# A change to a kernel

A Trainium2 kernel in raw Bass for eight cores. Each change is traced through the code before it is run; then its result is given, and at the end why.

## The inputs

From the reference program:

~~~python
kernel_name = 'mk_prb_d1_jaxref_1024_ba21f0'
def setup_inputs(seed: int = 0):
    np.random.seed(seed)
    _w = jnp.asarray
    def _L0_attn_setup():
        import jax, jax.numpy as jnp
        import numpy as np
        D_MODEL = 1024
        N_HEADS = 16
        HEAD_DIM = D_MODEL // N_HEADS
        ROPE_BASE = 10000.0
        def _rope_tables(T, dtype=jnp.float32):
            half = HEAD_DIM // 2
            inv_freq = 1.0 / ROPE_BASE ** (jnp.arange(0, HEAD_DIM, 2, dtype=jnp.float32) / HEAD_DIM)
            t = jnp.arange(T, dtype=jnp.float32)
            freqs = jnp.einsum('i,j->ij', t, inv_freq)
            return (jnp.cos(freqs).astype(dtype), jnp.sin(freqs).astype(dtype))
        def _apply_rotary(x, cos, sin):
            B, T, H, D = x.shape
            xr = x.reshape(B, T, H, D // 2, 2)
            x0, x1 = (xr[..., 0], xr[..., 1])
            c = cos[None, :, None, :]
            s = sin[None, :, None, :]
            out = jnp.stack([x0 * c - x1 * s, x0 * s + x1 * c], axis=-1)
            return out.reshape(B, T, H, D)
        key = jax.random.key(seed)
        ks = jax.random.split(key, 5)
        x = jax.random.normal(ks[0], (4, 1024, D_MODEL), dtype=jnp.float32)
        init = 1.0 / np.sqrt(D_MODEL)
        Wq = jax.random.uniform(ks[1], (D_MODEL, D_MODEL), jnp.float32, -init, init)
        Wk = jax.random.uniform(ks[2], (D_MODEL, D_MODEL), jnp.float32, -init, init)
        Wv = jax.random.uniform(ks[3], (D_MODEL, D_MODEL), jnp.float32, -init, init)
        Wo = jax.random.uniform(ks[4], (D_MODEL, D_MODEL), jnp.float32, -init, init)
        return {'x': x, 'Wq': Wq, 'Wk': Wk, 'Wv': Wv, 'Wo': Wo}
    _L0_attn_in = _L0_attn_setup()
    def _L0_ffn_setup():
        import jax, jax.numpy as jnp
        import numpy as np
        EMB_DIM = 1024
        HIDDEN = int(2 / 3 * 4 * EMB_DIM)
        NUM_EXPERTS = 8
        TOP_K = 2
        B, S = (4, 1024)
        key = jax.random.key(seed)
        ks = jax.random.split(key, 5)
        sc = 1.0 / np.sqrt(EMB_DIM)
        sh = 1.0 / np.sqrt(HIDDEN)
        return {'x': jax.random.normal(ks[0], (B, S, EMB_DIM), dtype=jnp.float32), 'Wg': jax.random.normal(ks[1], (NUM_EXPERTS, EMB_DIM), dtype=jnp.float32) * sc, 'W1': jax.random.normal(ks[2], (NUM_EXPERTS, HIDDEN, EMB_DIM), dtype=jnp.float32) * sc, 'W2': jax.random.normal(ks[3], (NUM_EXPERTS, HIDDEN, EMB_DIM), dtype=jnp.float32) * sc, 'W3': jax.random.normal(ks[4], (NUM_EXPERTS, EMB_DIM, HIDDEN), dtype=jnp.float32) * sh}
    _L0_ffn_in = _L0_ffn_setup()
    _d = {
        "L0_attn_x": _L0_attn_in["x"],
        "L0_attn_Wq": _L0_attn_in["Wq"],
        "L0_attn_Wk": _L0_attn_in["Wk"],
        "L0_attn_Wv": _L0_attn_in["Wv"],
        "L0_attn_Wo": _L0_attn_in["Wo"],
        "L0_ffn_Wg": _L0_ffn_in["Wg"],
        "L0_ffn_W1": _L0_ffn_in["W1"],
        "L0_ffn_W2": _L0_ffn_in["W2"],
        "L0_ffn_W3": _L0_ffn_in["W3"],
    }
    _x0 = _d["L0_attn_x"]
    _d["L0_attn_x"] = jax.random.normal(jax.random.fold_in(jax.random.key(seed), 1), (8, 2048, 1024), dtype=_x0.dtype)
    del _x0
    return _d
~~~

## The kernel

This version passes the check below. Parts that the changes do not touch are left out, as marked.

~~~python
import contextlib
import numpy as np
import concourse.bacc as bacc
import concourse.bass as bass
import concourse.mybir as mybir
from concourse.bass_utils import run_bass_kernel_spmd
F32 = mybir.dt.float32
BF16 = mybir.dt.bfloat16
I32 = mybir.dt.int32
AF = mybir.ActivationFunctionType
ALU = mybir.AluOpType
AX = mybir.AxisListType
T = 2048
D = 1024
KC = 8
NB = 16
NT = 4
NHP = 8
E = 8
HCH = 22
EPS = 1e-5
SCALE = 0.125
NBLK = 39
SLOTS = NBLK * 128
NPAIR = 20
NGRP = 5
HG = ((0, 6), (6, 12), (12, 17), (17, 22))
NQUAD = 10
NH = 8
NPT = 10
LAG = 2
ONES2 = float(np.array([0x3F803F80], np.uint32).view(np.float32)[0])
AHEAD = 3
ORDER = (1, 3, 6, 9, 12, 15, 14, 13, 11, 10, 8, 7, 5, 4, 2, 0)
NC_LN = 4
NC_MID = 9
NC_HALF = ((0, 0, 1, 1, 1, 2, 1, 2, 1, 2, 1, 1, 1, 1, 0, 0),
           (0, 0, 0, 0, 0, 1, 1, 1, 2, 1, 1, 1, 1, 1, 0, 0))
A_XN = 0
A_QA = 32768
A_KA = 65536
A_V = 98304
A_AO = 131584
A_W = 164352
A_PT = 180736
A_C1 = 190976
A_TMP = 193536
A_KEEP = 211968
A_END = 212800
A_XW = (201216, 205312, 180736, 184832)
A_RES = 188928
A_AOT = 197120
A_XG = 32768
A_W12 = (0, 112640)
A_W3 = ([145408 + c * 8192 for c in range(6)],
        [0, 8192, 16384, 24576, 112640, 120832])
A_SCR = 202752
A_HQ = (194560, 129024, 200704)
A_CMB = 145408
def n_ch(p):
    return (ORDER[p] + 4) // 4 if p < NB else 0
def groups_until(p, h):
    return sum(NH * n_ch(i) for i in range(p)) + h * n_ch(p)
def group_at(g):
    p = sum(groups_until(i, NH) <= g for i in range(NB))
    g -= groups_until(p, 0)
    return p, g // n_ch(p), g % n_ch(p)
def quad_blocks(q):
    return range(q * 4, min(q * 4 + 4, NBLK))
NPAIRS = HCH * NPAIR
NUNIT = 8 * NBLK
CH_HALF = sum(NH * n_ch(q) + 1 for q in range(NB))
GR_HALF = sum(NH * n_ch(q) for q in range(NB))
def build_nc():
# ... lines 75 to 80 left out
    wg_r = dt("wg_r", [128, 64], F32, kind="ExternalInput").ap()
    w12_l = dt("w12_l", [HCH, KC, 128, 2048], F32, kind="ExternalInput").ap()
    w3_l = dt("w3_l", [2, HCH, 128, 4096], F32, kind="ExternalInput").ap()
    ct_in = dt("ct", [128, 512], F32, kind="ExternalInput").ap()
# ... lines 85 to 92 left out
    res_d = dt("res_d", [T, D], F32).ap()
    mr_d = dt("mr_d", [2 * NB, NH, 256], BF16).ap()
    w3_b = dt("w3_b", [2, HCH, 128, 4096], BF16).ap()
    with contextlib.ExitStack() as ctx:
        en = ctx.enter_context
        base = (nc.sbuf_base + 31) // 32 * 32
        en(nc.sbuf_tensor("arena", [128, A_END], mybir.dt.uint8))
        def at(name, shape, dtype, off):
            return nc.alloc_sbuf_tensor_at(name, shape, dtype, offset=base + off)
        xn = at("xn", [128, KC * T], BF16, A_XN)
        xt = [at(f"xt{b}", [128, D], F32, A_QA + b * 4096) for b in range(NB)]
        xnr = at("xnr", [128, NB * D], BF16, A_AO)
# ... lines 105 to 119 left out
        ao = at("ao", [128, NB * D], BF16, A_AO)
        wv = [at(f"wv{k}", [128, 1024], BF16, A_PT + k * 2048 if k < 5 else A_AO + (k - 5) * 2048)
              for k in range(KC)]
        wqk = at("wqk", [128, 8192], BF16, A_W)
        wo = [at(f"wo{i}", [128, D], BF16, A_W + i * 2048) for i in range(NHP)]
# ... lines 125 to 138 left out
        xgr = [at(f"xgr{i}", [128, D], BF16, 112640 + i * 2048) for i in range(8)]
        xgT = at("xgT", [128, KC * SLOTS], BF16, A_XG)
        w12 = [[at(f"w12_{s}_{k}", [128, 2048], BF16, A_W12[s] + k * 4096) for k in range(KC)]
               for s in range(2)]
        sil = [at(f"sil{i}", [128, 256], F32, A_SCR + i * 1024) for i in range(2)]
        hid = [at(f"hid{i}", [128, 256], BF16, A_SCR + 2048 + i * 512) for i in range(4)]
        hst = [at(f"hst{i}", [128, 1024], BF16, A_SCR + 4096 + i * 2048) for i in range(2)]
        w3 = [[at(f"w3_{s}_{c}", [128, 4096], BF16, A_W3[s][c]) for c in range(6)]
              for s in range(2)]
        hq = [at(f"hq{i}", [128, 6 * 512], BF16, A_HQ[i]) for i in range(3)]
        yac = at("yac", [128, NBLK * 512], F32, A_XG)
        ya = [at(f"ya{i}", [128, 512], F32, 135168 + i * 2048) for i in range(2)]
        yb = [at(f"yb{i}", [128, 512], F32, 139264 + i * 2048) for i in range(2)]
        rb = [at(f"rb{i}", [128, 512], F32, (143360, 206848)[i]) for i in range(2)]
        ya2 = [at(f"yat{i}", [128, 512], F32, A_CMB + i * 2048) for i in range(8)]
        yb2 = [at(f"ybt{i}", [128, 512], F32, A_CMB + 16384 + i * 2048) for i in range(8)]
        rb2 = [at(f"rbt{i}", [128, 512], F32, A_CMB + 32768 + i * 2048) for i in range(8)]
        pp = en(nc.psum_tensor("pp", [128, 4096], F32))
        def sem(n):
            return en(nc.semaphore(n))
        c_i128f, c_tri, c_wgr, c_rc = sem("c_i128f"), sem("c_tri"), sem("c_wgr"), sem("c_rc")
        c_ct, c_st, c_i128b = sem("c_ct"), sem("c_st"), sem("c_i128b")
        d_x = [sem(f"d_x{g}") for g in range(4)]
        d_wqk, d_wv = sem("d_wqk"), sem("d_wv")
        d_wo, d_zero, d_scat = sem("d_wo"), sem("d_zero"), sem("d_scat")
        d_xgr = [sem(f"d_xgr{r}") for r in range(8)]
        d_mr, d_mw, d_qz = (sem("d_mr0"), sem("d_mr1")), sem("d_mw"), sem("d_qz")
        d_xw = [sem(f"d_xw{i}") for i in range(4)]
        d_res = (sem("d_res0"), sem("d_res1"))
        d_w12 = (sem("d_w120"), sem("d_w121"))
        d_hst = (sem("d_hst0"), sem("d_hst1"))
        d_w3 = (sem("d_w30"), sem("d_w31"))
        d_hq = [sem(f"d_hq{i}") for i in range(3)]
        d_y = sem("d_y")
        d_cv = [sem(f"d_cv{i}") for i in range(8)]
        d_g = (sem("d_g0"), sem("d_g1"))
        d_g2 = [sem(f"d_g2{i}") for i in range(8)]
        d_rb = (sem("d_rb0"), sem("d_rb1"))
        d_rb2 = [sem(f"d_rb2{i}") for i in range(8)]
        d_out = (sem("d_out0"), sem("d_out1"))
        d_out2 = [sem(f"d_out2{i}") for i in range(8)]
        g_zero, g_ones = sem("g_zero"), sem("g_ones")
        v_step = sem("v_step")
        v_var, v_xn, v_xnf = sem("v_var"), sem("v_xn"), sem("v_xnf")
        v_mask, v_dm, v_rt = sem("v_mask"), sem("v_dm"), sem("v_rt")
        a_sd, a_xnr, a_xn, a_e2 = sem("a_sd"), sem("a_xnr"), sem("a_xn"), sem("a_e2")
        p_xt, p_gate, p_rank = sem("p_xt"), sem("p_gate"), sem("p_rank")
        p_qk, p_qt, p_v, p_s1, p_s2, p_pv = (sem("p_qk"), sem("p_qt"), sem("p_v"), sem("p_s1"),
                                             sem("p_s2"), sem("p_pv"))
        v_rps, v_rp, v_mx, v_nm, v_ao = sem("v_rps"), sem("v_rp"), sem("v_mx"), sem("v_nm"), sem("v_ao")
        a_qt, a_v, a_ex, a_aot = sem("a_qt"), sem("a_v"), sem("a_ex"), sem("a_aot")
        p_xg, a_xg = sem("p_xg"), sem("a_xg")
        p_aot, p_wo, v_wo = sem("p_aot"), sem("p_wo"), sem("v_wo")
        p_h, p_tp, a_sil, a_ev, v_hid = sem("p_h"), sem("p_tp"), sem("a_sil"), sem("a_ev"), sem("v_hid")
        p_y, v_y, v_cmb = sem("p_y"), sem("v_y"), sem("v_cmb")
        block = en(nc.Block())
        xn_kt = xn[:].rearrange("p (k t) -> p k t", k=KC)
        qa_ht = qa[:].rearrange("p (h t) -> p h t", h=NH)
        ka_ht = ka[:].rearrange("p (h t) -> p h t", h=NH)
        va_bh = va[:].rearrange("p (b h c) -> p b h c", b=NB, h=16)
        ao_bh = ao[:].rearrange("p (b h c) -> p b h c", b=NB, h=16)
        xgT_ks = xgT[:].rearrange("p (k t) -> p k t", k=KC)
        yac_jn = yac[:].rearrange("p (j n) -> p j n", j=NBLK)
        gate_ps = pp[:, 3584:3712]
        rank_ps = pp[:, 3840:3976]
        @block.sync
        def _(e):
            def load_hq(n_quad):
                c0, c1 = HG[n_quad // NQUAD % 4]
                q = n_quad % NQUAD
                w = len(quad_blocks(q)) * 128
                hv = hq[n_quad % 3][:].rearrange("p (c t) -> p c t", c=6)
                e.dma_start(hv[:, 0:c1 - c0, 0:w],
                            hid_d[q, :, c0:c1, 0:w]
                            ).then_inc(d_hq[n_quad % 3], 16)
# ... lines 214 to 221 left out
            e.dma_start(snt[:], st_in).then_inc(c_st, 16)
            e.wait_ge(g_zero, 1)
            for j in range(NBLK):
                e.dma_start(xg[j * 128:(j + 1) * 128, :], zt[:]).then_inc(d_zero, 16)
            for half in range(2):
                if half == 1:
                    e.wait_ge(p_s2, GR_HALF)
                    e.dma_start(qa[64:66, :], qa[66:68, :]).then_inc(d_qz, 16)
                    e.wait_ge(p_qt, 2 * NB)
                    e.wait_ge(v_rp, 2 * NB)
                    for b in range(2):
                        e.dma_start(xw[b][:], x_in[b * 128:(b + 1) * 128, :]).then_inc(d_xw[b], 16)
                for p in range(NB):
                    e.wait_ge(v_mx, half * CH_HALF + groups_until(p, NH) + n_ch(p + 1) + p + 1)
                    e.dma_start(mr_d[half * NB + p], mrow[:]).then_inc(d_mw, 16)
                    e.wait_ge(d_mw, 16 * (half * NB + p + 1))
                    if half == 1 and p == 0:
                        e.wait_ge(d_qz, 16)
                    qb = ORDER[p]
                    e.dma_start(qa_ht[64:66, :, qb * 128:(qb + 1) * 128],
                                mr_d[half * NB + p].rearrange("h (r t) -> r h t", r=2)).then_inc(d_mr[p % 2], 16)
            e.wait_ge(p_pv, 2 * GR_HALF)
            e.wait_ge(d_scat, 16 * 2 * NB)
            e.wait_ge(v_ao, 4 * NB)
            for b in range(2, 4):
                e.dma_start(xw[b][:], x_in[b * 128:(b + 1) * 128, :]).then_inc(d_xw[b], 16)
            def load_rows(j):
                if j >= 8:
                    e.wait_ge(p_xg, j - 7)
                e.dma_start(xgr[j % 8][:], xg[j * 128:(j + 1) * 128, :]).then_inc(d_xgr[j % 8], 16)
            for j in range(8):
                load_rows(j)
            for b in range(NB):
                for j in range(8 + b * 2, min(10 + b * 2, NBLK)):
                    load_rows(j)
                e.wait_ge(v_wo, 2 * (b + 1))
                e.dma_start(res_d[b * 128:(b + 1) * 128, :], rs[b % 2][:]).then_inc(d_res[b % 2], 16)
                if b + 4 < NB:
                    e.dma_start(xw[b % 4][:],
                                x_in[(b + 4) * 128:(b + 5) * 128, :]).then_inc(d_xw[b % 4], 16)
            for c in range(HCH):
                for gi in range(NGRP):
                    g = c * NGRP + gi
                    e.wait_ge(a_ev, g + 1)
                    e.dma_start(hid_d[2 * gi:2 * gi + 2, :, c, :].rearrange("q p t -> p q t"),
                                hst[g % 2][:].rearrange("p (q t) -> p q t", q=2)).then_inc(d_hst[g % 2], 16)
                if c == 10:
                    for i in range(2):
                        e.wait_ge(d_hst[i], 16 * (((c + 1) * NGRP + 1 - i) // 2))
                    load_hq(0)
                if c == HCH - 2:
                    e.wait_ge(p_h, NPAIR * (HCH - 1))
                    e.wait_ge(d_cv[1], 16 * (HG[1][1] - HG[1][0]))
                    for cc in range(4):
                        e.dma_start(w3[1][cc][:], w3_b[0, HG[1][0] + cc]).then_inc(d_w3[1], 16)
# ... lines 277 to 284 left out
            for n_quad in range(1, 8 * NQUAD):
# ... lines 286 to 288 left out
                if n_quad >= 3:
                    po = n_quad - 3
                    e.wait_ge(p_y, (po // NQUAD) * NBLK + min((po % NQUAD) * 4 + 4, NBLK))
                load_hq(n_quad)
            for i in range(2):
# ... lines 294 to 297 left out
        def _(e):
            def cast_w3(m):
                h, c = m // HCH, m % HCH
                gh = sum(c >= c1 for _, c1 in HG)
                e.dma_start(w3_b[h, c], w3_l[h, c]).then_inc(d_cv[h * 4 + gh], 16)
# ... lines 303 to 326 left out
            for b in range(NB):
# ... lines 328 to 331 left out
                e.wait_ge(d_scat, 16 * 2 * (b + 1))
                if b >= 3 and b % 2 == 1 and b < 15:
                    cast_w3(m)
                    m += 1
                if b == 2:
                    for k in range(KC):
                        e.dma_start(wv[k][:], wv_l[:, k * 1024:(k + 1) * 1024]).then_inc(d_wv, 16)
            for half in range(2):
                if half == 0:
                    e.wait_ge(p_qk, NB)
                    for i in range(4):
                        e.dma_start(wqk[:, i * 2048:(i + 1) * 2048],
                                    wqk_l[1, :, i * 2048:(i + 1) * 2048]).then_inc(d_wqk, 16)
                else:
                    e.wait_ge(p_s2, GR_HALF)
                    for _ in range(NC_MID):
                        cast_w3(m)
                        m += 1
                    e.wait_ge(p_qk, 2 * NB)
                    e.wait_ge(p_v, NB)
                for p in range(NB):
                    if half == 1 or NC_HALF[half][p] > 0:
                        pm = min(p + 2, NB - 1)
                        e.wait_ge(d_mr[pm % 2], 16 * (half * NB // 2 + pm // 2 + 1))
                    if half == 1 and p == 2:
                        for i in range(NHP):
                            e.dma_start(wo[i][:], wo_r[i]).then_inc(d_wo, 16)
                    if half == 1 and p in (3, 4):
                        for k in range((p - 3) * 4, (p - 2) * 4):
                            e.dma_start(w12[0][k][:], w12_l[0, k]).then_inc(d_w12[0], 16)
                    for _ in range(NC_HALF[half][p]):
                        cast_w3(m)
                        m += 1
            e.wait_ge(p_wo, 2 * NB)
            e.wait_ge(p_xg, NBLK)
            for c in range(1, HCH):
                if c >= 2:
                    e.wait_ge(p_h, NPAIR * (c - 1))
                for k in range(KC):
                    e.dma_start(w12[c % 2][k][:], w12_l[c, k]).then_inc(d_w12[c % 2], 16)
            e.wait_ge(d_y, 16 * NQUAD)
            e.wait_ge(a_ev, HCH * NGRP)
            for i in range(2):
                e.wait_ge(d_hst[i], 16 * HCH * NGRP // 2)
# ... lines 376 to 392 left out
        def _(e):
            e.wait_ge(c_i128f, 16)
            e.wait_ge(c_wgr, 16)
            def gate(b):
                e.wait_ge(v_xnf, b + 1)
                for kc in range(KC):
                    r = e.matmul(pp[:, 3584 + b * 8:3592 + b * 8],
                                 xnf[b % 2][:, kc * 128:(kc + 1) * 128],
                                 wgr[:, kc * 8:(kc + 1) * 8], start=kc == 0, stop=kc == KC - 1)
                r.then_inc(p_gate, 1)
            for b in range(NB):
# ... lines 404 to 406 left out
                o = (b % 2) * 1024
                for kc in range(KC):
                    r = e.transpose(pp[:, o + kc * 128:o + (kc + 1) * 128],
                                    xt[b][:, kc * 128:(kc + 1) * 128], i128f[:])
# ... lines 411 to 429 left out
            def head_transposes(half, b):
                m = half * NB + b
                e.wait_ge(v_rp, m + 1)
                if m > 0:
                    e.wait_ge(a_qt, m)
                for i in range(16):
                    tp = pp[:, (4 + i // 8) * 512:(5 + i // 8) * 512].bitcast(BF16)
                    r = e.transpose(tp[0:64, (i % 8) * 128:(i % 8 + 1) * 128],
                                    qkr[m % 2][:, i * 64:(i + 1) * 64], i128b[:])
                r.then_inc(p_qt, 1)
            def project_qk(half):
                e.wait_ge(d_wqk, 64 * (half + 1))
                for b in range(NB):
                    m = half * NB + b
                    if b >= 2:
                        e.wait_ge(v_rps, m - 1)
                    for n in range(2):
                        o = (m % 2) * 1024 + n * 512
                        for k in range(KC):
                            r = e.matmul(pp[:, o:o + 512],
                                         xn[:, k * T + b * 128:k * T + (b + 1) * 128],
                                         wqk[:, k * 1024 + n * 512:k * 1024 + (n + 1) * 512],
                                         start=k == 0, stop=k == KC - 1)
                    r.then_inc(p_qk, 1)
                    if b > 0:
                        head_transposes(half, b - 1)
                head_transposes(half, NB - 1)
            project_qk(0)
            e.wait_ge(d_wv, 16 * KC)
            e.wait_ge(v_rps, NB)
            for b in range(NB):
                if b >= 2:
                    e.wait_ge(a_v, b - 1)
                for n in range(2):
                    o = (b % 2) * 1024 + n * 512
                    for k in range(KC):
                        r = e.matmul(pp[:, o:o + 512],
                                     xn[:, k * T + b * 128:k * T + (b + 1) * 128],
                                     wv[k][:, n * 512:(n + 1) * 512],
                                     start=k == 0, stop=k == KC - 1)
                r.then_inc(p_v, 1)
            for i in range(NBLK):
                e.reg_load(reg_e[i], tab[0:1, i:i + 1])
            n1 = 0
            n2 = 0
            npv = 0
            e.wait_ge(g_ones, 3)
            e.wait_ge(a_v, NB)
            def scores(p, h, c):
                nonlocal n1
                q = ORDER[p]
                w = min(512, (q + 1) * 128 - c * 512)
                last = c == n_ch(p) - 1
                o = (n1 % 3) * 512
                if n1 >= 3:
                    e.wait_ge(v_mx, n1 - 2)
                r = e.matmul(pp[:, o:o + w], qa_ht[:, h, q * 128:(q + 1) * 128],
                             ka_ht[:, h, c * 512:c * 512 + w], start=True, stop=not last)
                if last:
                    r = e.matmul(pp[:, o + w - 128:o + w], i128b[:], tri[:, 0:128],
                                 start=False, stop=True)
                r.then_inc(p_s1, 1)
                n1 += 1
            def max_rows(half, p):
                nonlocal n1
                o = (n1 % 3) * 512
                e.wait_ge(v_nm, half * NB + p + 1)
                e.wait_ge(v_mx, n1 - 2)
                e.transpose(pp[0:8, o:o + 128], nm[:, (p % 4) * 8:(p % 4) * 8 + 8],
                            i128f[:]).then_inc(p_s1, 1)
                n1 += 1
            def weighted(half, g, p, h, c):
                nonlocal npv
                q = ORDER[p]
                s = (half * NB + p) * 2 + h // 4
                if h % 4 == 0 and c == 0 and s >= 2:
                    e.wait_ge(v_ao, s - 1)
                e.wait_ge(a_ex, g + 1)
                o = (6 + s % 2) * 512 + (h % 4) * 65
                for kb in range(c * 4, min(c * 4 + 4, q + 1)):
                    r = e.matmul(pp[:, o:o + 65], pt[g % NPT][:, (kb - c * 4) * 128:(kb - c * 4 + 1) * 128],
                                 va_bh[:, kb, half * 8 + h, :], start=kb == 0, stop=kb == q)
                r.then_inc(p_pv, 1)
                npv += 1
            def turned(half, p, h, c):
                nonlocal n2
                q = ORDER[p]
                o = (3 + n2 % 3) * 512
                if n2 >= 3:
                    e.wait_ge(a_ex, n2 - 2)
                for kb in range(c * 4, min(c * 4 + 4, q + 1)):
                    oo = o + (kb - c * 4) * 128
                    r = e.matmul(pp[:, oo:oo + 128], ka_ht[:, h, kb * 128:(kb + 1) * 128],
                                 qa_ht[:, h, q * 128:(q + 1) * 128], start=True, stop=kb != q)
                    if kb == q:
                        r = e.matmul(pp[:, oo:oo + 128], i128b[:], tri[:, 128:256],
                                     start=False, stop=True)
                r.then_inc(p_s2, 1)
                n2 += 1
                lag = n2 - 1 - LAG
                if lag >= half * GR_HALF:
                    weighted(half, lag, *group_at(lag - half * GR_HALF))
            for half in range(2):
                if half == 1:
                    e.wait_ge(v_mx, CH_HALF)
                    e.wait_ge(a_ex, GR_HALF)
                    project_qk(1)
                    e.wait_ge(v_rps, 2 * NB)
                    e.wait_ge(d_qz, 16)
                e.wait_ge(a_qt, (half + 1) * NB)
                for i in range(-AHEAD, NB):
                    p = i + AHEAD
                    n_t = n_ch(i) if i >= 0 else 0
                    if i >= 0:
                        e.wait_ge(d_mr[i % 2], 16 * (half * NB // 2 + i // 2 + 1))
                    for h in range(NH):
                        if h == 0 and p == NB:
                            max_rows(half, NB - 1)
                        for c in range(max(n_ch(p), n_t)):
                            if c < n_ch(p):
                                scores(p, h, c)
                                if h == 0 and p > 0 and c == n_ch(p) - 1:
                                    max_rows(half, p - 1)
                            if c < n_t:
                                turned(half, i, h, c)
                for g in range((half + 1) * GR_HALF - LAG, (half + 1) * GR_HALF):
                    weighted(half, g, *group_at(g - half * GR_HALF))
            e.wait_ge(d_wo, 16 * NHP)
            e.wait_ge(v_mx, 2 * CH_HALF)
            def rows_out(b):
                e.wait_ge(a_aot, b + 1)
                if b >= 2:
                    e.wait_ge(v_wo, 2 * (b - 1))
                for n in range(2):
                    o = (b % 2) * 1024 + n * 512
                    for hp in range(NHP):
                        r = e.matmul(pp[:, o:o + 512], aot[b % 2][:, hp * 128:(hp + 1) * 128],
                                     wo[hp][:, n * 512:(n + 1) * 512],
                                     start=hp == 0, stop=hp == NHP - 1)
                    r.then_inc(p_wo, 1)
            def turn_rows(j):
                e.wait_ge(d_xgr[j % 8], 16 * (j // 8 + 1))
                if j >= 2:
                    e.wait_ge(a_xg, j - 1)
                tp = pp[:, (6 + j % 2) * 512:(7 + j % 2) * 512].bitcast(BF16)
                for k in range(KC):
                    r = e.transpose(tp[:, k * 128:(k + 1) * 128], xgr[j % 8][:, k * 128:(k + 1) * 128], i128b[:])
                r.then_inc(p_xg, 1)
            e.wait_ge(a_ex, 2 * GR_HALF)
            for b in range(NB):
                e.wait_ge(v_ao, 4 * NB)
                if b >= 2:
                    e.wait_ge(a_aot, b - 1)
                tp = pp[:, (4 + b % 2) * 512:(5 + b % 2) * 512].bitcast(BF16)
                for hp in range(NHP):
                    r = e.transpose(tp[:, hp * 128:(hp + 1) * 128],
                                    ao[:, b * D + hp * 128:b * D + (hp + 1) * 128], i128b[:])
                r.then_inc(p_aot, 1)
                if b > 0:
                    turn_rows(b * 2 - 2)
                    turn_rows(b * 2 - 1)
                    rows_out(b - 1)
            turn_rows(NB * 2 - 2)
            turn_rows(NB * 2 - 1)
            rows_out(NB - 1)
            for j in range(NB * 2, NBLK):
                turn_rows(j)
            e.wait_ge(v_wo, 2 * NB)
            e.wait_ge(a_aot, NB)
            def transposes(n):
                c, pi = n // NPAIR, n % NPAIR
                g = n // 4
                if pi % 4 == 0 and g >= 2:
                    e.wait_ge(a_ev, g - 1)
                e.wait_ge(v_hid, n + 1)
                tp = pp[:, (4 + g % 2) * 512:(5 + g % 2) * 512].bitcast(BF16)
                for j in range(min(2, NBLK - pi * 2)):
                    o = (pi % 4) * 256 + j * 128
                    r = e.transpose(tp[:, o:o + 128], hid[n % 4][:, j * 128:(j + 1) * 128], i128b[:])
                r.then_inc(p_tp, 1)
            for n in range(NPAIRS):
                c, pi = n // NPAIR, n % NPAIR
                if pi == 0:
                    e.wait_ge(d_w12[c % 2], 16 * KC * (c // 2 + 1))
                if n >= 4:
                    e.wait_ge(v_hid, n - 3)
                for j in range(min(2, NBLK - pi * 2)):
                    i = pi * 2 + j
                    if c == 0:
                        e.wait_ge(a_xg, i + 1)
                    v = e.snap(reg_e[i], min_val=0, max_val=1792)
                    for k in range(KC):
                        e.compute_val(v * 2 + (base + A_W12[c % 2] + k * 4096))
                    po = (n % 4) * 512 + j * 256
                    for k in range(KC):
                        r = e.matmul(pp[:, po:po + 256],
                                     xgT[:, k * SLOTS + i * 128:k * SLOTS + (i + 1) * 128],
                                     w12[c % 2][k][:, bass.ds(v, 256)],
                                     start=k == 0, stop=k == KC - 1)
                r.then_inc(p_h, 1)
                if n >= 2:
# ... lines 631 to 659 left out
        def _(e):
            def rows(b):
                e.wait_ge(v_xn, b + 1)
                e.copy(xnr[:, b * D:(b + 1) * D], xt[b][:]).then_inc(a_xnr, 1)
            def cols(b):
                e.wait_ge(v_xnf, b + 1)
                e.copy(xn_kt[:, :, b * 128:(b + 1) * 128],
                       xnf[b % 2][:].rearrange("p (k t) -> p k t", k=KC)).then_inc(a_xn, 1)
            for g in range(4):
                e.wait_ge(v_var, g + 1)
# ... lines 670 to 678 left out
            e.wait_ge(v_dm, 1)
            e.activation(gts[:, 32:48], gts[:, 48:64], AF.Exp).then_inc(a_e2, 1)
            e.wait_ge(p_xt, NB)
            def head_evicts(half, b):
                m = half * NB + b
                e.wait_ge(p_qt, m + 1)
                tq = pp[0:64, 2048:2560].bitcast(BF16).rearrange("p (h t) -> p h t", h=NH)
                tk = pp[0:64, 2560:3072].bitcast(BF16).rearrange("p (h t) -> p h t", h=NH)
                e.activation(qa_ht[0:64, :, b * 128:(b + 1) * 128], tq, AF.Copy, scale=SCALE)
                e.copy(ka_ht[0:64, :, b * 128:(b + 1) * 128], tk).then_inc(a_qt, 1)
            n2 = 0
            for half in range(2):
                if half == 1:
                    e.wait_ge(p_s2, GR_HALF)
                    e.wait_ge(p_s1, CH_HALF)
                for b in range(NB):
                    head_evicts(half, b)
                if half == 0:
                    for b in range(NB):
                        e.wait_ge(p_v, b + 1)
                        o = (b % 2) * 1024
                        e.copy(va_bh[:, b, :, 0:64],
                               pp[:, o:o + 1024].rearrange("p (h c) -> p h c", h=16)).then_inc(a_v, 1)
                for p in range(NB):
                    for h in range(NH):
                        for c in range(n_ch(p)):
                            w = min(512, (ORDER[p] + 1) * 128 - c * 512)
                            e.wait_ge(p_s2, n2 + 1)
                            if n2 >= NPT:
                                e.wait_ge(p_pv, n2 - NPT + 1)
                            o = (3 + n2 % 3) * 512
                            e.activation(pt[n2 % NPT][:, 0:w], pp[:, o:o + w], AF.Exp).then_inc(a_ex, 1)
                            n2 += 1
            def turned_rows(j):
                e.wait_ge(p_xg, j + 1)
                tp = pp[:, (6 + j % 2) * 512:(7 + j % 2) * 512].bitcast(BF16)
                e.copy(xgT_ks[:, :, j * 128:(j + 1) * 128],
                       tp.rearrange("p (k t) -> p k t", k=KC)).then_inc(a_xg, 1)
            for b in range(NB):
                e.wait_ge(p_aot, b + 1)
                if b >= 2:
                    e.wait_ge(p_wo, 2 * (b - 1))
                tp = pp[:, (4 + b % 2) * 512:(5 + b % 2) * 512].bitcast(BF16)
                e.copy(aot[b % 2][:], tp).then_inc(a_aot, 1)
                if b > 0:
                    turned_rows(b * 2 - 2)
                    turned_rows(b * 2 - 1)
            for j in range(NB * 2 - 2, NBLK):
                turned_rows(j)
            def evict(g):
                w = min(1024, SLOTS - (g % NGRP) * 1024)
                e.wait_ge(p_tp, g * 4 + 4)
                if g >= 2:
                    e.wait_ge(d_hst[g % 2], 16 * (g // 2))
                tp = pp[:, (4 + g % 2) * 512:(5 + g % 2) * 512].bitcast(BF16)
                e.copy(hst[g % 2][:, 0:w], tp[:, 0:w]).then_inc(a_ev, 1)
            e.wait_ge(v_wo, 2 * NB)
            for n in range(NPAIRS):
                w = min(2, NBLK - (n % NPAIR) * 2)
                e.wait_ge(p_h, n + 1)
                if n >= 2:
                    e.wait_ge(v_hid, n - 1)
                hv = pp[:, (n % 4) * 512:(n % 4) * 512 + 512].rearrange("p (j s) -> p j s", j=2)
                e.activation(sil[n % 2][:].rearrange("p (j s) -> p j s", j=2)[:, 0:w, :],
                             hv[:, 0:w, 0:128], AF.Silu).then_inc(a_sil, 1)
                if n % 4 == 1 and n >= 5:
                    evict(n // 4 - 1)
            evict(HCH * NGRP - 1)
            def store_y(h, q):
                blks = quad_blocks(q)
                e.wait_ge(v_y, (h * 4 + 3) * NBLK + blks[-1] + 1)
                e.dma_start(y_d[h][blks[0] * 128:(blks[-1] + 1) * 128, :]
                            .rearrange("(j p) n -> p j n", p=128),
                            yac_jn[:, blks[0]:blks[-1] + 1, :]).then_inc(d_y, 16)
            def load_w3(i, cc):
                h, (c0, c1) = i // 4, HG[i % 4]
                if cc < c1 - c0:
                    e.wait_ge(d_cv[i], 16 * (c1 - c0))
                    e.dma_start(w3[i % 2][cc][:], w3_b[h, c0 + cc]).then_inc(d_w3[i % 2], 16)
            def res_half(tb):
                e.dma_start(rb[tb % 2][:], res_d[tb * 128:(tb + 1) * 128, 0:512]).then_inc(d_rb[tb % 2], 16)
            def out_half(tb):
                e.wait_ge(v_cmb, tb + 1)
                e.dma_start(out[tb * 128:(tb + 1) * 128, 0:512], ya[tb % 2][:]).then_inc(d_out[tb % 2], 16)
# ... lines 763 to 768 left out
            for s in range(1, 7):
# ... lines 770 to 772 left out
                for i in range(NBLK):
                    if i % 5 == 0 and i <= 25:
                        e.wait_ge(p_y, s * NBLK + i)
                        load_w3(s + 1, i // 5)
                    if s == 3 and i % 4 == 3:
                        store_y(0, i // 4)
                    if s in (4, 5) and i >= 13 and (i - 13) * 2 % 7 < 2:
                        tb = (s - 4) * 8 + (i - 13) * 2 // 7
                        out_half(tb)
# ... lines 782 to 797 left out
        def _(e):
            n_step = 0
            def step(r):
                nonlocal n_step
                n_step += 1
                r.then_inc(v_step, 1)
                e.wait_ge(v_step, n_step)
            mv = lnst[:, 0:32].rearrange("p (b s) -> p b s", s=2)
            def stats(g):
                e.wait_ge(d_x[g], 16 * 4)
                for b in range(g * 4, g * 4 + 4):
                    e.bn_stats(bns[:, b * 12:b * 12 + 6], xt[b][:, 0:512])
                    r = e.bn_stats(bns[:, b * 12 + 6:b * 12 + 12], xt[b][:, 512:1024])
                step(r)
                for b in range(g * 4, g * 4 + 4):
                    r = e.bn_aggr(lnst[:, b * 2:b * 2 + 2], bns[:, b * 12:b * 12 + 12])
                step(r)
                e.tensor_scalar(lnst[:, 48 + g * 4:52 + g * 4], mv[:, g * 4:g * 4 + 4, 1], EPS, None,
                                ALU.add).then_inc(v_var, 1)
            def norm(g):
                e.wait_ge(a_sd, g + 1)
                step(e.reciprocal(lnst[:, 64 + g * 4:68 + g * 4], lnst[:, 32 + g * 4:36 + g * 4]))
                step(e.scalar_tensor_tensor(lnst[:, 80 + g * 4:84 + g * 4], mv[:, g * 4:g * 4 + 4, 0],
                                            -1.0, lnst[:, 64 + g * 4:68 + g * 4], ALU.mult, ALU.mult))
                for b in range(g * 4, g * 4 + 4):
                    e.tensor_scalar(xt[b][:], xt[b][:], lnst[:, 64 + b:65 + b], lnst[:, 80 + b:81 + b],
                                    ALU.mult, ALU.add).then_inc(v_xn, 1)
            def gather_cols(b):
                e.wait_ge(p_xt, b + 1)
                if b >= 2:
                    e.wait_ge(p_gate, b - 1)
                    e.wait_ge(a_xn, b - 1)
                o = (b % 2) * 1024
                e.tensor_copy(xnf[b % 2][:], pp[:, o:o + 1024]).then_inc(v_xnf, 1)
# ... lines 832 to 838 left out
            def be(i):
                return rt[i][:, 0:128].rearrange("p (b e) -> p b e", e=8)
            def cb(a):
                return a.unsqueeze(2).to_broadcast([128, NB, 8])
# ... lines 843 to 895 left out
            def rope(half):
                for b in range(NB):
                    m = half * NB + b
                    ps = pp[:, (m % 2) * 1024:(m % 2) * 1024 + 1024]
                    cs = cst[:, b * 32:(b + 1) * 32].unsqueeze(1).to_broadcast([128, 32, 32])
                    sn = snt[:, b * 64:(b + 1) * 64].rearrange("p (s f) -> p s f", s=2)
                    pg = ps.rearrange("p (g s f) -> p g s f", g=16, s=2)
                    tg = t2[:].rearrange("p (g s f) -> p g s f", g=16, s=2)
                    e.wait_ge(p_qk, m + 1)
                    e.tensor_tensor(t1[:].rearrange("p (g f) -> p g f", g=32),
                                    ps.rearrange("p (g f) -> p g f", g=32), cs, ALU.mult)
                    for s in range(2):
                        r = e.tensor_tensor(tg[:, :, s, :], pg[:, :, 1 - s, :],
                                            sn[:, s, :].unsqueeze(1).to_broadcast([128, 16, 32]), ALU.mult)
                    r.then_inc(v_rps, 1)
                    e.wait_ge(v_rps, m + 1)
                    if m >= 2:
                        e.wait_ge(p_qt, m - 1)
                    e.tensor_tensor(qkr[m % 2][:], t1[:], t2[:], ALU.add).then_inc(v_rp, 1)
                    e.wait_ge(v_rp, m + 1)
            n1 = 0
            cm_hc = cmx[:].rearrange("p (s h c) -> p s h c", s=4, h=NH)
            def maxima(p, h):
                nonlocal n1
                for c in range(n_ch(p)):
                    w = min(512, (ORDER[p] + 1) * 128 - c * 512)
                    o = (n1 % 3) * 512
                    e.wait_ge(p_s1, n1 + 1)
                    e.reduce_max(cm_hc[:, p % 4, h, c:c + 1], pp[:, o:o + w], axis=AX.X).then_inc(v_mx, 1)
                    n1 += 1
            def neg_max(p):
                e.wait_ge(v_mx, n1)
                e.reduce_max(nm[:, (p % 4) * 8:(p % 4) * 8 + 8], cm_hc[:, p % 4, :, 0:n_ch(p)],
                             axis=AX.X, negate=True).then_inc(v_nm, 1)
            def max_rows(half, p):
                nonlocal n1
                o = (n1 % 3) * 512
                e.wait_ge(p_s1, n1 + 1)
                if half * NB + p >= 1:
                    e.wait_ge(d_mw, 16 * (half * NB + p))
                step(e.tensor_copy(mrow[0:8, 0:128], pp[0:8, o:o + 128]))
                e.tensor_tensor(mrow[0:8, 128:256], pp[0:8, o:o + 128], mrow[0:8, 0:128],
                                ALU.subtract).then_inc(v_mx, 1)
                n1 += 1
            def attended(half, p, s):
                u = (half * NB + p) * 2 + s
                e.wait_ge(p_pv, half * GR_HALF + groups_until(p, s * 4 + 4))
                o = (6 + u % 2) * 512
                ps = pp[:, o:o + 260].rearrange("p (h c) -> p h c", h=4)
                ri = rinv[:, (u % 2) * 4:(u % 2) * 4 + 4]
                if u >= 2:
                    e.wait_ge(v_ao, u - 1)
                step(e.reciprocal(ri, ps[:, :, 64]))
                e.tensor_tensor(ao_bh[:, ORDER[p], half * 8 + s * 4:half * 8 + s * 4 + 4, :], ps[:, :, 0:64],
                                ri.unsqueeze(2).to_broadcast([128, 4, 64]),
                                ALU.mult).then_inc(v_ao, 1)
            for half in range(2):
                rope(half)
                e.wait_ge(d_scat, 16 * 2 * NB)
                for i in range(-AHEAD, NB):
                    p = i + AHEAD
                    for h in range(NH):
                        if p < NB:
                            maxima(p, h)
                        if h == 0 and 0 < p <= NB:
                            max_rows(half, p - 1)
                        if h == 2 and i > 0:
                            attended(half, i - 1, 1)
                        if h == 6 and i >= 0:
                            attended(half, i, 0)
                    if p < NB:
                        neg_max(p)
                attended(half, NB - 1, 1)
            for b in range(NB):
                e.wait_ge(d_xw[b % 4], 16 * (b // 4 + 1))
                if b >= 2:
                    e.wait_ge(d_res[b % 2], 16 * (b // 2))
                for n in range(2):
                    k = b * 2 + n
                    o = (b % 2) * 1024 + n * 512
                    e.wait_ge(p_wo, k + 1)
# ... lines 977 to 979 left out
            for n in range(NPAIRS):
                w = min(2, NBLK - (n % NPAIR) * 2)
                e.wait_ge(a_sil, n + 1)
                if n >= 4:
# ... lines 984 to 988 left out
            def combine(tb):
                p = tb % 2
                e.wait_ge(d_rb[p], 16 * (tb // 2 + 1))
                e.wait_ge(d_g[p], 32 * (tb // 2 + 1))
                step(e.scalar_tensor_tensor(ya[p][:], ya[p][:], gts[:, tb:tb + 1], rb[p][:],
                                            ALU.mult, ALU.add))
                e.scalar_tensor_tensor(ya[p][:], yb[p][:], gts[:, 16 + tb:17 + tb], ya[p][:],
                                       ALU.mult, ALU.add).then_inc(v_cmb, 1)
            n_cmb = 0
            for s in range(8):
                for i in range(NBLK):
# ... lines 1000 to 1007 left out
                    else:
                        e.wait_ge(v_y, u - NBLK + 1)
                        e.tensor_tensor(yj, yj, pp[:, bank * 512:(bank + 1) * 512],
                                        ALU.add).then_inc(v_y, 1)
                    if s in (4, 5) and i >= 10 and (i - 10) * 2 // 7 > n_cmb - (s - 4) * 8 - 1 and n_cmb < (s - 3) * 8:
                        combine(n_cmb)
                        n_cmb += 1
# ... lines 1015 to 1023 left out
def _moving(w):
    return np.ascontiguousarray(w.T.reshape(8, 128, -1).transpose(1, 0, 2)).reshape(128, -1)
def _pairs_apart(w):
    return w.reshape(16, 32, 2, 1024).transpose(0, 2, 1, 3).reshape(1024, 1024)
def kernel(L0_attn_x, L0_attn_Wq, L0_attn_Wk, L0_attn_Wv, L0_attn_Wo,
# ... lines 1029 to 1044 left out
    HPAD = HCH * 128
# ... lines 1046 to 1070 left out
    rc[:, 0:128] = np.tile(8.0 - np.arange(8), 16)[None, :]
    rc[:, 128:256] = np.tile(128.0 * np.arange(16), 8)[None, :]
# ... lines 1073 to 1085 left out
~~~

## The check

Each version is built for the chip and then run in the instruction-level simulator with its race detector on. The run must end, and the outputs must be finite and agree with the reference within bounds. A version can fail by a data race, a semaphore race, a deadlock, NaN or inf, wrong values, a read of memory that it has not written, or a refusal by the build. The simulator fills memory that was never written with NaN and refuses most reads of bytes that still belong to an earlier tile.

## Change 1, to the kernel above

~~~diff
--- before.py
+++ after.py
@@ -30,12 +30,12 @@
 NPT = 10
 LAG = 2
 ONES2 = float(np.array([0x3F803F80], np.uint32).view(np.float32)[0])
-AHEAD = 3
+AHEAD = (5, 3)
 ORDER = (1, 3, 6, 9, 12, 15, 14, 13, 11, 10, 8, 7, 5, 4, 2, 0)
 NC_LN = 4
-NC_MID = 9
-NC_HALF = ((0, 0, 1, 1, 1, 2, 1, 2, 1, 2, 1, 1, 1, 1, 0, 0),
-           (0, 0, 0, 0, 0, 1, 1, 1, 2, 1, 1, 1, 1, 1, 0, 0))
+NC_MID = 6
+NC_HALF = ((0, 1, 1, 2, 2, 2, 2, 2, 2, 2, 1, 0, 0, 0, 0, 0),
+           (0, 0, 0, 0, 0, 2, 2, 2, 2, 2, 1, 0, 0, 0, 0, 0))
 A_XN = 0
 A_QA = 32768
 A_KA = 65536
@@ -162,7 +162,7 @@
         d_wqk, d_wv = sem("d_wqk"), sem("d_wv")
         d_wo, d_zero, d_scat = sem("d_wo"), sem("d_zero"), sem("d_scat")
         d_xgr = [sem(f"d_xgr{r}") for r in range(8)]
-        d_mr, d_mw, d_qz = (sem("d_mr0"), sem("d_mr1")), sem("d_mw"), sem("d_qz")
+        d_mr, d_mw, d_qz = [sem(f"d_mr{i}") for i in range(8)], sem("d_mw"), sem("d_qz")
         d_xw = [sem(f"d_xw{i}") for i in range(4)]
         d_res = (sem("d_res0"), sem("d_res1"))
         d_w12 = (sem("d_w120"), sem("d_w121"))
@@ -239,7 +239,7 @@
                         e.wait_ge(d_qz, 16)
                     qb = ORDER[p]
                     e.dma_start(qa_ht[64:66, :, qb * 128:(qb + 1) * 128],
-                                mr_d[half * NB + p].rearrange("h (r t) -> r h t", r=2)).then_inc(d_mr[p % 2], 16)
+                                mr_d[half * NB + p].rearrange("h (r t) -> r h t", r=2)).then_inc(d_mr[p % 8], 16)
             e.wait_ge(p_pv, 2 * GR_HALF)
             e.wait_ge(d_scat, 16 * 2 * NB)
             e.wait_ge(v_ao, 4 * NB)
@@ -252,8 +252,9 @@
             for j in range(8):
                 load_rows(j)
             for b in range(NB):
-                for j in range(8 + b * 2, min(10 + b * 2, NBLK)):
-                    load_rows(j)
+                for j in range(b * 3 + 2, min(b * 3 + 5, NBLK)):
+                    if j >= 8:
+                        load_rows(j)
                 e.wait_ge(v_wo, 2 * (b + 1))
                 e.dma_start(res_d[b * 128:(b + 1) * 128, :], rs[b % 2][:]).then_inc(d_res[b % 2], 16)
                 if b + 4 < NB:
@@ -352,7 +353,7 @@
                 for p in range(NB):
                     if half == 1 or NC_HALF[half][p] > 0:
                         pm = min(p + 2, NB - 1)
-                        e.wait_ge(d_mr[pm % 2], 16 * (half * NB // 2 + pm // 2 + 1))
+                        e.wait_ge(d_mr[pm % 8], 16 * (half * 2 + pm // 8 + 1))
                     if half == 1 and p == 2:
                         for i in range(NHP):
                             e.dma_start(wo[i][:], wo_r[i]).then_inc(d_wo, 16)
@@ -455,26 +456,22 @@
                         head_transposes(half, b - 1)
                 head_transposes(half, NB - 1)
             project_qk(0)
-            e.wait_ge(d_wv, 16 * KC)
-            e.wait_ge(v_rps, NB)
-            for b in range(NB):
-                if b >= 2:
-                    e.wait_ge(a_v, b - 1)
-                for n in range(2):
-                    o = (b % 2) * 1024 + n * 512
-                    for k in range(KC):
-                        r = e.matmul(pp[:, o:o + 512],
-                                     xn[:, k * T + b * 128:k * T + (b + 1) * 128],
-                                     wv[k][:, n * 512:(n + 1) * 512],
-                                     start=k == 0, stop=k == KC - 1)
-                r.then_inc(p_v, 1)
             for i in range(NBLK):
                 e.reg_load(reg_e[i], tab[0:1, i:i + 1])
             n1 = 0
             n2 = 0
             npv = 0
             e.wait_ge(g_ones, 3)
-            e.wait_ge(a_v, NB)
+            def project_v(u):
+                b, n = u // 2, u % 2
+                if n == 0 and b >= 2:
+                    e.wait_ge(a_v, b - 1)
+                o = 1536 + (b % 2) * 1024 + n * 512
+                for k in range(KC):
+                    r = e.matmul(pp[:, o:o + 512], xn[:, k * T + b * 128:k * T + (b + 1) * 128],
+                                 wv[k][:, n * 512:(n + 1) * 512], start=k == 0, stop=k == KC - 1)
+                if n == 1:
+                    r.then_inc(p_v, 1)
             def scores(p, h, c):
                 nonlocal n1
                 q = ORDER[p]
@@ -537,11 +534,17 @@
                     e.wait_ge(v_rps, 2 * NB)
                     e.wait_ge(d_qz, 16)
                 e.wait_ge(a_qt, (half + 1) * NB)
-                for i in range(-AHEAD, NB):
-                    p = i + AHEAD
+                n_v = 0
+                for i in range(-AHEAD[half], NB):
+                    p = i + AHEAD[half]
                     n_t = n_ch(i) if i >= 0 else 0
+                    if i == 0 and half == 0:
+                        while n_v < 2 * NB:
+                            project_v(n_v)
+                            n_v += 1
+                        e.wait_ge(a_v, NB)
                     if i >= 0:
-                        e.wait_ge(d_mr[i % 2], 16 * (half * NB // 2 + i // 2 + 1))
+                        e.wait_ge(d_mr[i % 8], 16 * (half * 2 + i // 8 + 1))
                     for h in range(NH):
                         if h == 0 and p == NB:
                             max_rows(half, NB - 1)
@@ -552,6 +555,11 @@
                                     max_rows(half, p - 1)
                             if c < n_t:
                                 turned(half, i, h, c)
+                            if half == 0 and i < 0 and n1 * 4 // 11 > n_v and n_v < 2 * NB:
+                                if n_v == 0:
+                                    e.wait_ge(d_wv, 16 * KC)
+                                project_v(n_v)
+                                n_v += 1
                 for g in range((half + 1) * GR_HALF - LAG, (half + 1) * GR_HALF):
                     weighted(half, g, *group_at(g - half * GR_HALF))
             e.wait_ge(d_wo, 16 * NHP)
@@ -586,14 +594,11 @@
                                     ao[:, b * D + hp * 128:b * D + (hp + 1) * 128], i128b[:])
                 r.then_inc(p_aot, 1)
                 if b > 0:
-                    turn_rows(b * 2 - 2)
-                    turn_rows(b * 2 - 1)
                     rows_out(b - 1)
-            turn_rows(NB * 2 - 2)
-            turn_rows(NB * 2 - 1)
+                    for j in range(b * 3 - 6, min(b * 3 - 3, NBLK)):
+                        if j >= 0:
+                            turn_rows(j)
             rows_out(NB - 1)
-            for j in range(NB * 2, NBLK):
-                turn_rows(j)
             e.wait_ge(v_wo, 2 * NB)
             e.wait_ge(a_aot, NB)
             def transposes(n):
@@ -696,7 +701,7 @@
                 if half == 0:
                     for b in range(NB):
                         e.wait_ge(p_v, b + 1)
-                        o = (b % 2) * 1024
+                        o = 1536 + (b % 2) * 1024
                         e.copy(va_bh[:, b, :, 0:64],
                                pp[:, o:o + 1024].rearrange("p (h c) -> p h c", h=16)).then_inc(a_v, 1)
                 for p in range(NB):
@@ -720,11 +725,9 @@
                     e.wait_ge(p_wo, 2 * (b - 1))
                 tp = pp[:, (4 + b % 2) * 512:(5 + b % 2) * 512].bitcast(BF16)
                 e.copy(aot[b % 2][:], tp).then_inc(a_aot, 1)
-                if b > 0:
-                    turned_rows(b * 2 - 2)
-                    turned_rows(b * 2 - 1)
-            for j in range(NB * 2 - 2, NBLK):
-                turned_rows(j)
+                for j in range(b * 3 - 6, min(b * 3 - 3, NBLK)):
+                    if j >= 0:
+                        turned_rows(j)
             def evict(g):
                 w = min(1024, SLOTS - (g % NGRP) * 1024)
                 e.wait_ge(p_tp, g * 4 + 4)
@@ -952,8 +955,8 @@
             for half in range(2):
                 rope(half)
                 e.wait_ge(d_scat, 16 * 2 * NB)
-                for i in range(-AHEAD, NB):
-                    p = i + AHEAD
+                for i in range(-AHEAD[half], NB):
+                    p = i + AHEAD[half]
                     for h in range(NH):
                         if p < NB:
                             maxima(p, h)
~~~

### Trace

1. The hunks, in diff order.
   - Constants: `AHEAD` becomes (5, 3); `NC_MID` and `NC_HALF` move the casts.
   - `d_mr` grows from 2 to 8 semaphores.
   - Sync: the mr write increments `d_mr[p % 8]`; row loads go three per block.
   - Gpsimd: its `d_mr` wait is re-indexed.
   - PE: the V projection leaves its own block, becomes `project_v`, moves from columns 0.. to 1536.. (banks 3-6) and is interleaved with early scores. `turn_rows` goes three per block, after `rows_out`.
   - ScalarE: V eviction offset and `turned_rows` order.
   - VectorE: loop bounds.

2. Cast total. Old: `NC_LN` 4, six in the scatter loop (b = 3, 5, ..., 13), 9, 15 and 10, giving 44 = 2 × 22. New: 4 + 6 + 6 + 17 + 11 = 44. `cast_w3(m)` still ends at m = 43, so every `d_cv` group still fills.

3. Does a look-ahead of 5 overrun the four slots of `cmx` and `nm`? VectorE writes slot p % 4 in `maxima(p, h)` and reads it in `neg_max(p)` in the same iteration. `nm` slot p is read by PE's `max_rows(p)` after the first head of p+1. VectorE's own `max_rows` waits `p_s1` for that transpose before it proceeds, so `neg_max(p+4)` comes far later. Depth in i does not enter these lifetimes.

4. Score stream order. Scores and row transposes still run p = 0, 1, 2, ..., with n1 % 3 banks and `e.wait_ge(v_mx, n1 - 2)`. The sync wait `groups_until(p, NH) + n_ch(p + 1) + p + 1` counts only that stream. It holds for p = 0 (8 + 1 + 1 = 10) and for p = 15, where `n_ch(16)` is 0.

5. Can two mr DMAs share a semaphore in flight? The Trainium skill's DMA page warns that two DMAs on one semaphore can satisfy a wait early. Entries p and p+8 share. The write for p+8 needs the rows transposed after `scores(p+9, 0)`, issued at i = p+4 in half 0 and i = p+6 in half 1. PE has by then passed `e.wait_ge(d_mr[i % 8], ...)` for i = p. The chain PE wait, `p_s1`, `v_mx`, sync orders them. Between halves, all sixteen waits precede `p_s2 = GR_HALF`. Values: half 0 gives 16 and 32, half 1 gives 48 and 64; the formula `16 * (half * 2 + i // 8 + 1)` matches. Gpsimd's pm uses the same formula; half 0, p = 1 waits `d_mr[3] >= 16`.

6. Removed waits. The old block held `d_wv`, `v_rps >= NB` and `a_v >= NB`. For `v_rps`: `head_transposes(0, 15)` waits `v_rp >= 16`, and rope waits `v_rps` before incrementing `v_rp`. So reads of banks 0-3 are over before scores (0-2) or `project_v` (3). For `d_wv`: the interleaved call waits it when `n_v == 0`, and the first call comes at n1 = 3 (3*4//11 = 1), well before the i == 0 flush. `reg_load` of `tab` now precedes the `d_wv` wait; the writer of `tab` is in left-out lines, and PE has waited for all 16 ropes by then.

7. Banks of `project_v`. b even covers 1536-2560 (banks 3, 4), b odd 2560-3584 (5, 6). Head evictions read banks 4 and 5, and PE waits `a_qt >= 16` before the loop. Reuse at b >= 2 waits `a_v >= b - 1`, the eviction of b - 2. ScalarE reads the same offset after `p_v >= b + 1`. Each 512-column matmul fills exactly one bank, and its group is closed before another opens there. Scores meanwhile use only 0-2.

8. Do turned scores (3-5) or weighted sums (6, 7) meet V still in PSUM? At i == 0 of half 0 the loop flushes to 32 units and waits `a_v >= 16`. Interleaving alone: p = 0..4 have 1+1+2+3+4 = 11 chunks per head, 88 scores and 4 row transposes, n1 = 92, 92*4//11 = 33, enough for 32. Both routes complete V.

9. Memory now alive longer: `wv` at A_PT (5 × 2048 = 10240 bytes, ending at 190976 = A_C1) and in the first 6144 bytes of A_AO. `pt` fills the same A_PT range and is written only after ScalarE has evicted all V and seen `p_s2`. `ao` is first written by `attended(0, 0, 0)`, behind `p_pv`. Might `cmx`, `nm` or `mrow` overlap `wv`? Their offsets are left out, but they are live together with `pt` and `ao` in the old loop, so those ranges exclude them. `w12[0]` over `xn` waits `p_v` and `p_qk`.

10. Deadlock in the attention loop. VectorE blocks in `attended(i-1, 1)` at h = 2 after `maxima(p, 2)`. PE needs only the second turned group of i to issue the last weighted group of i - 1, reached by h = 1 even with one chunk. At h = 6, `attended(i, 0)` needs groups through head 3, triggered by head 5. PE's weighted head 4 needs `v_ao` from the h = 2 call. None depends on the look-ahead. During i < 0 PE waits only on ScalarE's evictions, which need `p_v` alone. At p = 16 (i = 11) the last row transpose sits at h = 0 on both engines; p > 16 adds none.

11. Gathered rows. PE: b = 2 turns 0-2, b = 3 turns 3-5, b = 14 turns 36-38, b = 15 none; 39 in all. ScalarE has identical ranges after its `aot` copy. Sync: b = 2 loads 8-10, b = 12 loads 38; 0-7 are preloaded.

12. Cycle check there. Sync at b waits at most `p_xg >= 3b - 3`; PE finishes exactly 3b - 3 turns in iteration b. That needs `rows_out(b-1)`, thus `v_wo >= 2(b-2)` and `a_aot >= b`. VectorE's inputs for those come from sync iterations before b. The rows turned in iteration b were loaded at sync b - 2 or before. PE's `turn_rows(2)` waits `a_xg >= 1`: ScalarE at b = 2 needs `p_aot >= 3`, already issued, and `p_wo >= 2` from iteration 1. At b = 14, ScalarE needs `p_wo >= 26`, from PE iteration 13. The order closes without a loop.

13. Row hazards. Banks 6 and 7 are reused behind `a_xg >= j - 1`, and the first use follows `v_ao >= 64`. `xgr` slots are rewritten after `p_xg >= j - 7`. `aot` copies wait `p_wo`; `rows_out` stays on banks 0-3 with `v_wo`. The hidden-layer matmuls still wait `a_xg >= i + 1`.

14. Weighing. No fault emerged. The riskiest new access is `project_v` into banks 3-6 beside live scores and ahead of the turned scores; `e.wait_ge(a_qt, (half + 1) * NB)` closes its start and `e.wait_ge(a_v, NB)` its end. Residual doubt lies in left-out lines that might use `AHEAD` or `tab`. The forecast is a pass.

Verdict before the run: it passes the check (chance of passing: 88 in 100).

### Result

The version passed the check.

## Why change 1 passed

A near version failed with a semaphore race:

~~~text
SemaphoreRace: PE (I-3020) waits for semaphore $124 d_mr0 >= 16, which can be met by SP (I-287) (incremented it to 16) and also by SP (I-295) (incremented it to 32): on hardware the wait may pass after either.
~~~

From that version to this one:

~~~diff
--- before.py
+++ after.py
@@ -163,5 +163,5 @@
         d_wo, d_zero, d_scat = sem("d_wo"), sem("d_zero"), sem("d_scat")
         d_xgr = [sem(f"d_xgr{r}") for r in range(8)]
-        d_mr, d_mw, d_qz = (sem("d_mr0"), sem("d_mr1")), sem("d_mw"), sem("d_qz")
+        d_mr, d_mw, d_qz = [sem(f"d_mr{i}") for i in range(8)], sem("d_mw"), sem("d_qz")
         d_xw = [sem(f"d_xw{i}") for i in range(4)]
         d_res = (sem("d_res0"), sem("d_res1"))
@@ -240,5 +240,5 @@
                     qb = ORDER[p]
                     e.dma_start(qa_ht[64:66, :, qb * 128:(qb + 1) * 128],
-                                mr_d[half * NB + p].rearrange("h (r t) -> r h t", r=2)).then_inc(d_mr[p % 2], 16)
+                                mr_d[half * NB + p].rearrange("h (r t) -> r h t", r=2)).then_inc(d_mr[p % 8], 16)
             e.wait_ge(p_pv, 2 * GR_HALF)
             e.wait_ge(d_scat, 16 * 2 * NB)
@@ -354,5 +354,5 @@
                     if half == 1 or NC_HALF[half][p] > 0:
                         pm = min(p + 2, NB - 1)
-                        e.wait_ge(d_mr[pm % 2], 16 * (half * NB // 2 + pm // 2 + 1))
+                        e.wait_ge(d_mr[pm % 8], 16 * (half * 2 + pm // 8 + 1))
                     if half == 1 and p == 2:
                         for i in range(NHP):
@@ -545,5 +545,5 @@
                         e.wait_ge(a_v, NB)
                     if i >= 0:
-                        e.wait_ge(d_mr[i % 2], 16 * (half * NB // 2 + i // 2 + 1))
+                        e.wait_ge(d_mr[i % 8], 16 * (half * 2 + i // 8 + 1))
                     for h in range(NH):
                         if h == 0 and p == NB:
~~~

The easiest place to break was the wait before `turned` reads rows 64-65 of `qa_ht`. With `AHEAD = (5, 3)`, half 0 transposes the maxima of entry q at i = q - 4. Entry 2's transpose is therefore issued at i = -2, before PE reaches its `d_mr` wait at i = 0.

The near version kept `d_mr[p % 2]`, so entries 0 and 2 shared `d_mr0`. The message reports PE's `d_mr0 >= 16` met by SP I-287 (to 16) and SP I-295 (to 32). The message prints no p, but in the printed code only the DMAs of even p increment `d_mr0`, so its first two counts, 16 and 32, come from entries 0 and 2 of half 0. The rule is in the message. The Trainium skill's DMA page gives the general hazard: two DMAs in flight on one semaphore can fill a count together.

At the old look-ahead of 3, entry i + 2 was transposed in iteration i, after that iteration's wait, so two semaphores were enough.

Now `.then_inc(d_mr[p % 8], 16)` pairs p, within a half, only with p + 8. In half 0 that transpose comes at i = p + 4, after PE's `e.wait_ge(d_mr[i % 8], 16 * (half * 2 + i // 8 + 1))` for i = p. The chain `p_s1`, `v_mx`, SP carries the order. Half 1 gives i = p + 6. Between the halves, SP's wait for `p_s2` at `GR_HALF` is met only after all of PE's half-0 `d_mr` waits.

On a chip. No chip run of this version is shown, and a pass in the simulator leaves that open.

The trace in hindsight. The forecast was right. Step 5 decided it: it named the shared-semaphore hazard and placed entry p + 8 at i = p + 4 and p + 6, both correct. It did not say that two semaphores would fail, and for the Pool wait it checked only the formula.

Step 10 is false where it says "PE waits only on ScalarE's evictions" during i < 0. PE also waits `v_mx` in `scores`, `v_mx` and `v_nm` in `max_rows`, and `d_wv` before the first `project_v`. None of these closes a cycle in the printed lines.

The counts 44, 92, 33 and 39 recount correctly. Step 2's 4 casts for `NC_LN` and step 6's `tab` rested on left-out lines. The pass settles in the simulator the doubt about unseen uses of `AHEAD` or `tab`.

To carry over. When a look-ahead is deepened, recount for each DMA semaphore which later DMA on it can be issued before the consumer's wait for the earlier one, and check that the rotation is long enough to put it after that wait or after the earlier DMA's increment.
